# Two chunked linear-attention layers with quantised feed-forward projections over sequence tiles

A Trainium2 kernel in raw Bass, and a series of changes to it. Each change is traced through the code, then its result is given.

Each compute engine walks the same ordered list of steps and executes those it has code for: `PREPARE`, `FIRST` for tile 0, `BODY` in a loop over tiles 1 to `TILES - 2`, then `LAST` and `FINISH`. Every step outside `NO_BANK` owns one numbered unit, and unit `u` uses PSUM bank `u % BANKS`. TensorE's `take` waits on `empty` until the bank's previous unit has been evacuated, `read` waits on `full`, and `done` waits for the evacuation of a named unit. VectorE and ScalarE move banks into SBUF buffers such as `qk`, `scores` and `xqT`, Pool decays the running states and does part of the normalisation arithmetic, and the sync engine loads `xin` and `table` and stores `ffn`. Named semaphores such as `xhat`, `x3_ready`, `b_ready` and `out_free` order everything that does not go through a bank.

## The inputs

The reference program's inputs, by name, type and shape:

~~~text
L0_attn_a_x: float32 [4, 2048, 512]
L0_attn_a_Wq: float32 [512, 1024]
L0_attn_a_Wk: float32 [512, 1024]
L0_attn_a_Wv: float32 [512, 1024]
L0_attn_a_Wo: float32 [1024, 512]
L0_attn_a_bo: float32 [512]
L0_attn_b_q_w: float32 [512, 512]
L0_attn_b_k_w: float32 [512, 512]
L0_attn_b_v_w: float32 [512, 512]
L0_attn_b_Wq: float32 [16, 16, 32]
L0_attn_b_Wk: float32 [16, 16, 32]
L0_attn_b_g_w: float32 [256, 512]
L0_attn_b_g_b: float32 [256]
L0_attn_b_base_decay_logits: float32 [16, 16]
L0_attn_b_out_w: float32 [512, 512]
L0_attn_b_out_b: float32 [512]
L0_attn_b_ln_g: float32 [512]
L0_attn_b_ln_b: float32 [512]
L0_ffn_rhs: float32 [512, 512]
~~~

## The kernel

This version passes the check below. Parts that the changes do not touch are left out, as marked.

~~~python
from contextlib import ExitStack
import numpy as np
import concourse.bass as bass
from concourse import mybir
F32 = mybir.dt.float32
F16 = mybir.dt.float16
BF16 = mybir.dt.bfloat16
U32 = mybir.dt.uint32
ALU = mybir.AluOpType
ACT = mybir.ActivationFunctionType
AX_X = mybir.AxisListType.X
ABSMAX = bass.bass_isa.ReduceOp.absmax
P = 128
BATCH, SEQ, D = 4, 2048, 512
KD = D // P
T = 256
C = T // P
TILES = BATCH * SEQ // T
PER_SEQ = SEQ // T
HA, DA = 16, 64
PAIRS = HA // 2
VA = DA + 1
GROUPS = [(0, 1, 2), (3, 4, 5), (6, 7)]
INNER_A = HA * DA
KA = INNER_A // P
EPS_A = 0.001
HB, DB, R = 16, 32, 16
BB = HB * DB // P
HPB = HB // BB
MID = 64
LN_EPS = 1e-5
INT8_MAX = 127.0
MAGIC = 1.5 * 2.0 ** 23
PREPARE = ([("norm_a", c) for c in range(C)] + [("xT_a", c) for c in range(C)]
           + [("v_a", c, g) for c in range(C) for g in range(2)])
FINISH = [(n, 1, c) for c in range(C) for n in ("norm_f", "round_f", "qT_f", "mm_f")]
BODY = [("norm_f", 1, 0), ("qk_a", 0), ("qk_a", 1), ("qk_a", 2), ("norm_f", 1, 1), ("round_f", 1, 0),
        ("qk_a", 3), ("qk_a", 4), ("qT_f", 1, 0), ("mm_f", 1, 0), ("bias_a", 0), ("round_f", 1, 1), ("qk_a", 5),
        ("qT_f", 1, 1), ("qk_a", 6), ("mm_f", 1, 1), ("bias_a", 1), ("kt_a", 0, 0), ("s_a", 0, 0, 0),
        ("s_a", 0, 0, 1), ("qk_a", 7), ("s_a", 0, 1, 0), ("s_a", 0, 1, 1), ("kt_a", 0, 1), ("o_a", 0, 0),
        ("s_a", 0, 2, 0), ("s_a", 0, 2, 1), ("u_a", 0, 0), ("o_a", 0, 1), ("u_a", 0, 1), ("o_a", 0, 2),
        ("u_a", 0, 2), ("kt_a", 1, 0), ("s_a", 1, 0, 0), ("s_a", 1, 0, 1), ("kt_a", 1, 1), ("aT_a", 0, 0),
        ("aT_a", 0, 1), ("s_a", 1, 1, 0), ("s_a", 1, 1, 1), ("norm_a", 0), ("o_a", 1, 0), ("wo_a", 0),
        ("norm_f", 0, 0), ("round_f", 0, 0), ("s_a", 1, 2, 0), ("s_a", 1, 2, 1), ("xT_a", 0), ("o_a", 1, 1),
        ("u_a", 1, 0), ("u_a", 1, 1), ("o_a", 1, 2), ("norm_a", 1), ("u_a", 1, 2), ("keep_a",), ("qT_f", 0, 0),
        ("aT_a", 1, 0), ("v_a", 0, 0), ("mm_f", 0, 0), ("aT_a", 1, 1), ("v_a", 0, 1), ("norm_b", 0),
        ("wo_a", 1), ("xT_b", 0), ("xT_a", 1), ("norm_f", 0, 1), ("round_f", 0, 1), ("v_b", 0), ("g_b", 0),
        ("v_a", 1, 0), ("qT_f", 0, 1), ("v_a", 1, 1), ("mm_f", 0, 1), ("norm_b", 1), ("q_b", 0), ("q_b", 1),
        ("k_b", 0), ("k_b", 1), ("xT_b", 1), ("q2_b", 0), ("q2_b", 1), ("k2_b", 0), ("qr_b", 0), ("k2_b", 1),
        ("qr_b", 1), ("g_b", 1), ("kr_b", 0), ("v_b", 1), ("kT_b", 0), ("kr_b", 1), ("s_b", 0, 0),
        ("s_b", 0, 1), ("s_b", 0, 2), ("s_b", 0, 3), ("kT_b", 1), ("y_b", 0, 0), ("y_b", 0, 1), ("u_b", 0),
        ("s_b", 1, 0), ("s_b", 1, 1), ("out_b", 0), ("s_b", 1, 2), ("s_b", 1, 3), ("norm_o", 0), ("y_b", 1, 0),
        ("y_b", 1, 1), ("u_b", 1), ("out_b", 1), ("norm_o", 1)]
FIRST = [s for s in BODY if s not in FINISH]
LAST = [s for s in BODY if s not in PREPARE]
NO_BANK = ("norm_a", "norm_f", "round_f", "norm_b", "norm_o", "keep_a", "bias_a", "q2_b", "k2_b")
BANKS = 8
SETUP_UNITS = 25
def units(order):
    return [s for s in order if s[0] not in NO_BANK]
USES = len(units(BODY)) // BANKS
assert len(units(BODY)) % BANKS == 0
LEAD = [(PREPARE, -1, SETUP_UNITS), (FIRST, 0, SETUP_UNITS + len(units(PREPARE)))]
LOOP_UNITS = LEAD[1][2] + len(units(FIRST))
TAIL = [(LAST, TILES - 1, LOOP_UNITS + (TILES - 2) * len(units(BODY)))]
TAIL.append((FINISH, TILES, TAIL[0][2] + len(units(LAST))))
def hybrid_kernel(nc, x, Wq, Wk, Wv, Wo, bo, q_w, k_w, v_w, Wqr, Wkr, g_w, g_b, logits, out_w, out_b, ln_g, ln_b,
                  rhs, tables, out):
    ctx = ExitStack()
    with ctx:
        def sb(name, shape, dt=F32):
            return ctx.enter_context(nc.sbuf_tensor(name, shape, dt))
        def sem(name):
            return ctx.enter_context(nc.semaphore(name))
        wa = {n: (sb(f"w{n}_hi", [P, KD, INNER_A], F16), sb(f"w{n}_lo", [P, KD, INNER_A], F16)) for n in "qkv"}
        wo = (sb("wo_hi", [P, KA, D], F16), sb("wo_lo", [P, KA, D], F16))
        wb = {n: (sb(f"wb{n}_hi", [P, KD, D], F16), sb(f"wb{n}_lo", [P, KD, D], F16)) for n in "qkv"}
# ... lines 78 to 84 left out
        SQ, SK, SV, SO, SBQ, SBK, SBV, SBG = range(8)
# ... lines 86 to 131 left out
        def part(at, *shape):
            n = int(np.prod(shape))
            names = "abcd"[:len(shape)]
            return region[:, at:at + n].rearrange(f"p ({' '.join(names)}) -> p {' '.join(names)}",
                                                  **dict(zip(names, shape)))
        def halves(at, *shape):
            n = int(np.prod(shape)) // 2
            return region[:, at:at + n].bitcast(F16).rearrange("p (k t) -> p k t", k=shape[0])
# ... lines 140 to 165 left out
        ps = [ctx.enter_context(nc.psum_tensor(f"bank{i}", [P, 512], F32)) for i in range(BANKS)]
# ... lines 167 to 216 left out
        def after_setup(eng):
            for n in ready:
                eng.wait_ge(ready[n], 1)
        class Tile:
# ... lines 221 to 238 left out
            def take(self, *step):
                u = self.taken[self.unit[step] % BANKS] = self.unit[step]
                if u >= BANKS:
                    self.eng.wait_ge(empty[u % BANKS], self.use[u // BANKS])
                return ps[u % BANKS], full[u % BANKS]
            def bank(self, *step):
                u = self.unit[step]
                return ps[u % BANKS], full[u % BANKS]
            def read(self, *step):
                u = self.unit[step]
                self.eng.wait_ge(full[u % BANKS], self.use[u // BANKS + 1])
                return ps[u % BANKS], empty[u % BANKS]
            def done(self, *step):
                u = self.unit[step]
                if self.taken.get(u % BANKS, u) > u:
                    return
                self.eng.wait_ge(empty[u % BANKS], self.use[u // BANKS + 1])
        def run(eng, steps_of):
            def walk(t, order):
                steps = steps_of(t)
                for name, *at in order:
                    if name in steps:
                        steps[name](*at)
            for order, t, base in LEAD:
                walk(Tile(eng, order, t, base), order)
            with eng.Fori(1, TILES - 1) as it:
                walk(Tile(eng, BODY, it, LOOP_UNITS, True), BODY)
            for order, t, base in TAIL:
                walk(Tile(eng, order, t, base), order)
        NAT = [("q", Wq, SQ), ("k", Wk, SK), ("v", Wv, SV), ("o", Wo, SO)]
        TRN = [("bq", q_w, SBQ), ("bk", k_w, SBK), ("bv", v_w, SBV), ("g", g_w, SBG), ("out", out_w, None)]
        parts = {"q": wa["q"], "k": wa["k"], "v": wa["v"], "o": wo, "bq": wb["q"], "bk": wb["k"], "bv": wb["v"],
                 "g": wg}
        TASKS = NAT + TRN + [("rhs", rhs, None)]
        block = ctx.enter_context(nc.Block())
        @block.sync
        def _(sp):
            for row, src in ((bo_row, bo), (outb_row, out_b), (lng_row, ln_g), (lnb_row, ln_b), (gb_row, g_b)):
                sp.dma_start(row[:, :], src.rearrange("(a n) -> a n", a=1).to_broadcast([P, src.shape[0]]))\
                    .then_inc(s_row, 16)
            sp.wait_ge(s_zero, 2)
            for hl in range(HPB):
                for dst, src in ((0, Wqr), (2, Wkr)):
                    sp.dma_start(rank_n[32 * hl:32 * hl + R, dst, :, 32 * hl:32 * hl + DB],
                                 src.rearrange("(b l) r d -> l r b d", l=HPB)[hl]).then_inc(s_rank, 16)
                with nc.allow_non_contiguous_dma(reason="1 KB of logits"):
                    sp.dma_start(logit[32 * hl:32 * hl + R, :],
                                 logits.rearrange("(b l) r -> l r b", l=HPB)[hl]).then_inc(s_logit, 16)
            for n, (name, src, _) in enumerate(TASKS):
                if n >= 2:
                    sp.wait_ge(s_read, n - 1)
                rows = src.shape[0] // P
                sp.dma_start(stage[n % 2][:, 0:rows * src.shape[1]].rearrange("p (k n) -> p k n", k=rows),
                             src.rearrange("(k p) n -> p k n", p=P)).then_inc(s_load[n % 2], 16)
            for c in range(C):
                sp.dma_start(ffn[:, c, :], ln_b.rearrange("(a n) -> a n", a=1).to_broadcast([P, D]))\
                    .then_inc(out_free[c], 16)
            def load_x(t):
                sp.dma_start(xin[:, :, :], x[t].rearrange("(c p) d -> p c d", p=P)).then_inc(x_loaded, 16)
            def load_table(t):
                sp.dma_start(table[:, :], tables[t]).then_inc(table_loaded, 16)
            def store(t, counts):
                for c in range(C):
                    sp.wait_ge(out_ready, counts[c])
                    sp.dma_start(out[t][c * P:(c + 1) * P, :], ffn[:, c, :]).then_inc(out_free[c], 16)
            def next_loads(t, counts):
                sp.wait_ge(xhat["a"], counts[1])
                sp.wait_ge(xbias, counts[1])
                load_x(t)
                sp.wait_ge(x3_ready, counts[1])
                load_table(t)
            sp.wait_ge(kdec_used, 1)
            load_x(0)
            load_table(0)
            next_loads(1, [c + 1 for c in range(C)])
            with sp.Fori(1, TILES - 1) as it:
                prev = [sp.snap(it * C + (c + 1 - C)) for c in range(C)]
                counts = [sp.snap(it * C + (c + 1)) for c in range(C)]
                store(it - 1, prev)
                next_loads(it + 1, counts)
            for t in (TILES - 2, TILES - 1):
                store(t, [C * t + c + 1 for c in range(C)])
            for c in range(C):
                sp.wait_ge(out_free[c], 16 * (TILES + 1))
        @block.gpsimd
        def _(pool):
            pool.memset(scores[:, :, :], 0.0).then_inc(s_zero, 1)
            pool.memset(logit[:, :], 0.0).then_inc(s_zero, 1)
            pool.memset(ident[:, :], 0.0).then_inc(s_pool, 1)
            pool.memset(causal[:, :], 1.0).then_inc(s_pool, 1)
            pool.memset(blocks[:, :], 0.0).then_inc(s_pool, 1)
            pool.memset(zero[:, :], 0.0)
            pool.memset(half[:, :], -0.5)
            pool.memset(eps[:, :], LN_EPS)
            for g in range(2):
                pool.memset(state_a[:, g * PAIRS // 2:(g + 1) * PAIRS // 2, :], 0.0).then_inc(kept_a, 1)
            pool.memset(state_b[:, :, :], 0.0).then_inc(b_ready, 1)
            pool.wait_ge(s_pool, 3)
            pool.affine_select(out=ident[:, :], in_=ident[:, :], compare_op=ALU.not_equal, fill=1.0, base=0,
                               pattern=[[-1, P]], channel_multiplier=1).then_inc(s_pool, 1)
            pool.affine_select(out=causal[:, :], in_=causal[:, :], compare_op=ALU.is_ge, fill=0.0, base=0,
# ... lines 340 to 356 left out
            def steps_of(t):
                def inverse_std(n, c, counts):
                    pool.wait_ge(mv[n], counts[c])
                    pool.tensor_tensor(var_eps[:, c:c + 1], mean_var[:, c, 1:2], eps[:, :], ALU.add)\
                        .then_inc(ve[n], 1)
                    pool.wait_ge(ve[n], counts[c])
                    pool.tensor_tensor(rstd[:, c:c + 1], var_eps[:, c:c + 1], half[:, :], ALU.pow)\
                        .then_inc(rs[n], 1)
                def norm_a(c):
                    inverse_std("a", c, t.next)
                def bias_a(c):
                    if not t.first:
                        pool.wait_ge(out_ready, t.prev[c])
                    pool.wait_ge(x_loaded, t.dmas)
                    pool.tensor_tensor(xw[:, c, :], xin[:, c, :], bo_row[:, :], ALU.add).then_inc(xbias, 1)
                def keep_a():
                    t.done("u_a", 1, 2)
                    pool.wait_ge(table_loaded, t.dmas)
                    for g in range(2):
                        h = slice(g * PAIRS // 2, (g + 1) * PAIRS // 2)
                        pool.tensor_tensor(state_a[:, h, :], state_a[:, h, :],
                                           keep[:, :, None].to_broadcast([P, PAIRS // 2, 2 * VA]), ALU.mult)\
                            .then_inc(kept_a, 1)
                def norm_f(w, c):
                    inverse_std(f"f{w}", c, t.prev if w else t.chunk)
                def mm_f(w, c):
                    t.done("mm_f", w, c)
                    if w == 0:
                        pool.tensor_tensor(xw[:, c, :], xw[:, c, :], xh[:, c, :], ALU.add).then_inc(x2_ready, 1)
                    else:
                        pool.wait_ge(x3_ready, t.prev[c])
                        pool.tensor_tensor(ffn[:, c, :], xw[:, c, :], ffn[:, c, :], ALU.add).then_inc(out_ready, 1)
                def norm_b(c):
                    inverse_std("b", c, t.chunk)
                def xT_b(c):
                    t.read("xT_b", c)
                    pool.tensor_tensor(xh[:, c, :], xh[:, c, :], outb_row[:, :], ALU.add).then_inc(xh_bias, 1)
                def g_b(c):
                    pool.wait_ge(gate_ready, t.chunk[c])
                    pool.tensor_tensor(gate[:, c, :], gate[:, c, :], k_decay[:, :], ALU.mult)\
                        .then_inc(gate_k_ready, 1)
                def qr_b(i):
                    if i == 1:
                        t.read("qr_b", 1)
                        for c in range(C):
                            z = zero[:, :, None].to_broadcast([P, HB, DB - R])
                            pool.tensor_tensor(khat[:, c, :, R:DB], z, z, ALU.add).then_inc(pads_zero, 1)
                def u_b(c):
                    t.done("u_b", c)
                    pool.wait_ge(b_ready, t.chunk[c])
                    pool.tensor_tensor(state_b[:, :, :], state_b[:, :, :], u_tmp, ALU.add).then_inc(b_added, 1)
                    pool.wait_ge(b_added, t.chunk[c])
                    decay = pool.tensor_tensor(state_b[:, :, :], state_b[:, :, :],
                                               decay128[:, :, None].to_broadcast([P, BB, P]), ALU.mult)
                    if c < C - 1:
                        decay.then_inc(b_ready, 1)
                    else:
                        decay.then_inc(b_decayed, 1)
                        pool.wait_ge(b_decayed, t.tiles)
                        pool.tensor_tensor(state_b[:, :, :], state_b[:, :, :],
                                           keep[:, :, None].to_broadcast([P, BB, P]), ALU.mult)\
                            .then_inc(b_ready, 1)
                def norm_o(c):
                    inverse_std("o", c, t.chunk)
                    pool.wait_ge(xhat["o"], t.chunk[c])
                    pool.tensor_tensor(xh[:, c, :], xh[:, c, :], lng_row[:, :], ALU.mult).then_inc(lg_done, 1)
                    pool.wait_ge(lg_done, t.chunk[c])
                    pool.tensor_tensor(xh[:, c, :], xh[:, c, :], lnb_row[:, :], ALU.add).then_inc(lb_done, 1)
                    pool.wait_ge(lb_done, t.chunk[c])
                    pool.tensor_tensor(xw[:, c, :], xw[:, c, :], xh[:, c, :], ALU.add).then_inc(x3_ready, 1)
# ... lines 427 to 430 left out
        def _(pe):
            def transposes(bank, src, n, id_):
                for i in range(n):
                    last = nc.tensor.transpose(bank[:, i * P:(i + 1) * P], src(i), id_)
                return last
            unit = [0]
            def take():
                u = unit[0]
                unit[0] += 1
                if u >= BANKS:
                    pe.wait_ge(empty[u % BANKS], u // BANKS)
                return ps[u % BANKS], full[u % BANKS]
            pe.wait_ge(s_pool, 10)
            pe.wait_ge(rank_ready, 1)
            for j in range(4):
                bank, f = take()
                transposes(bank, lambda b: rank_n[:, j, b, :], BB, ident[:, :]).then_inc(f, 1)
            pe.wait_ge(kdec_ready, 1)
            bank, f = take()
            transposes(bank, lambda b: k_decay_t[:, b, :], BB, ident[:, :]).then_inc(f, 1)
            for n, (name, src, slot) in enumerate(TASKS):
                if name not in ("bq", "bk", "bv", "g", "out"):
# ... lines 453 to 456 left out
                for k in range(KD):
                    bank, f = take()
                    transposes(bank, lambda i: st[:, i, k * P:(k + 1) * P], rows, ident[:, :]).then_inc(f, 1)
            assert unit[0] == SETUP_UNITS
            after_setup(pe)
            def three_pass(o, a, b, first, last):
                nc.tensor.matmul(o, a[0], b[0], start=first, stop=False)
                nc.tensor.matmul(o, a[0], b[1], start=False, stop=False)
                return nc.tensor.matmul(o, a[1], b[0], start=False, stop=last)
            def steps_of(t):
                def x_part(k, s, hi=xT_hi, lo=xT_lo):
                    return hi[:, k, s], lo[:, k, s]
                def xa_part(k, s):
                    return x_part(k, s, xaT_hi, xaT_lo)
                def w_part(w, k, s):
                    return w[0][:, k, s], w[1][:, k, s]
                def tok(c):
                    return slice(c * P, (c + 1) * P)
                def xT_a(c):
                    bank, f = t.take("xT_a", c)
                    pe.wait_ge(xhat["a"], t.next[c])
                    transposes(bank, lambda k: ffn[:, c, k * P:(k + 1) * P], KD, ident[:, :]).then_inc(f, 1)
                def qk_a(m):
                    bank, f = t.take("qk_a", m)
                    for j, n in enumerate("qk"):
                        for k in range(KD):
                            last = three_pass(bank[:, j * T:(j + 1) * T], w_part(wa[n], k, tok(m)),
                                              xa_part(k, slice(0, T)), k == 0, k == KD - 1)
                    last.then_inc(f, 1)
                def v_a(c, g):
                    bank, f = t.take("v_a", c, g)
                    t.done("xT_a", c)
                    for k in range(KD):
                        last = three_pass(bank[:, :], xa_part(k, tok(c)), w_part(wa["v"], k, slice(g * 512, g * 512 + 512)),
                                          k == 0, k == KD - 1)
                    last.then_inc(f, 1)
                def kt_a(c, g):
                    bank, f = t.take("kt_a", c, g)
                    if c == 0:
                        t.done("qk_a", 4 * g + 3)
                    transposes(bank, lambda i: qk[:, 4 * g + i, 1, tok(c)], 4, ident[:, :]).then_inc(f, 1)
                def s_a(c, g, p):
                    bank, f = t.take("s_a", c, g, p)
                    if c == 0:
                        t.done("qk_a", GROUPS[g][-1])
                    h = slice(64 * p, 64 * p + 64)
                    for i, m in enumerate(GROUPS[g]):
                        last = nc.tensor.matmul(bank[:, i * P:(i + 1) * P], qk[h, m, 1, tok(c)], qk[h, m, 0, tok(c)],
                                                start=True, stop=True)
                    last.then_inc(f, 1)
                def o_a(c, g):
                    bank, f = t.take("o_a", c, g)
                    if c == 0:
                        pe.wait_ge(kept_a, t.chunk[1])
                    else:
                        t.done("u_a", 0, g)
                    for p in range(2):
                        t.done("s_a", c, g, p)
                    for i, m in enumerate(GROUPS[g]):
                        at = i * 2 * VA
                        nc.tensor.matmul(bank[:, at:at + 2 * VA], qk[:, m, 0, tok(c)], state_a[:, m, :],
                                         start=True, stop=False, skip_group_check=True)
                        for p in range(2):
                            last = nc.tensor.matmul(bank[:, at + p * VA:at + (p + 1) * VA],
                                                    scores[:, 2 * (g % 2) + p, i * P:(i + 1) * P],
                                                    va[:, c, 2 * m + p, :], start=False, stop=p == 1,
                                                    skip_group_check=True)
                    last.then_inc(f, 1)
                def u_a(c, g):
                    bank, f = t.take("u_a", c, g)
                    if g == 0:
# ... lines 528 to 533 left out
                    last.then_inc(f, 1)
                def aT_a(c, g):
                    bank, f = t.take("aT_a", c, g)
                    t.done("o_a", c, 1 if g == 0 else 2)
                    transposes(bank, lambda i: attn[:, (4 * g + i) * P:(4 * g + i + 1) * P], 4, ident[:, :])\
                        .then_inc(f, 1)
                def wo_a(c):
                    bank, f = t.take("wo_a", c)
                    for g in range(2):
                        t.done("aT_a", c, g)
                    for k in range(KA):
                        last = three_pass(bank[:, :], (aT_hi[:, k, :], aT_lo[:, k, :]), w_part(wo, k, slice(0, D)),
                                          k == 0, k == KA - 1)
                    last.then_inc(f, 1)
                def qT_f(w, c):
                    bank, f = t.take("qT_f", w, c)
                    pe.wait_ge(quantised[w], (t.prev if w else t.chunk)[c])
                    transposes(bank[:, 0:256].bitcast(BF16), lambda k: xq[:, c, k * P:(k + 1) * P], KD,
                               ident_b[:, :]).then_inc(f, 1)
                def mm_f(w, c):
                    bank, f = t.take("mm_f", w, c)
                    t.done("qT_f", w, c)
                    for k in range(KD):
                        last = nc.tensor.matmul(bank[:, :], xqT[:, k, :], rhs_q[:, k, :], start=k == 0,
                                                stop=k == KD - 1)
                    last.then_inc(f, 1)
                def xT_b(c):
                    bank, f = t.take("xT_b", c)
                    pe.wait_ge(xhat["b"], t.chunk[c])
                    transposes(bank, lambda k: xh[:, c, k * P:(k + 1) * P], KD, ident[:, :]).then_inc(f, 1)
                def qk_b(n, i, c):
                    if c == 0:
# ... lines 566 to 574 left out
                    if c > 0:
                        last.then_inc(f, 1)
                def v_b(c):
                    bank, f = t.take("v_b", c)
                    t.done("xT_b", c)
                    for k in range(KD):
                        last = three_pass(bank[:, :], x_part(k, tok(c)), w_part(wb["v"], k, slice(0, D)),
                                          k == 0, k == KD - 1)
                    last.then_inc(f, 1)
                def g_b(c):
                    bank, f = t.take("g_b", c)
                    t.done("xT_b", c)
                    for k in range(KD):
                        last = three_pass(bank[:, 0:HB * R], x_part(k, tok(c)), w_part(wg, k, slice(0, HB * R)),
                                          k == 0, k == KD - 1)
                    last.then_inc(f, 1)
                def kr_b(c):
                    bank, f = t.take("kr_b", c)
                    for i in range(2):
# ... lines 594 to 600 left out
                    last.then_inc(f, 1)
                def qr_b(i):
                    bank, f = t.take("qr_b", i)
                    t.done("q_b", i)
                    for b in range(2):
                        for j in range(2):
                            last = nc.tensor.matmul(bank[:, b * T:(b + 1) * T], rankq[:, j, 2 * i + b, :],
                                                    rot[:, 0, j, 2 * i + b, :], start=j == 0, stop=j == 1)
                    last.then_inc(f, 1)
                def kT_b(c):
                    bank, f = t.take("kT_b", c)
                    t.done("kr_b", c)
                    pe.wait_ge(pads_zero, t.chunk[c])
                    transposes(bank, lambda b: khat[:, c, HPB * b:HPB * b + HPB, :].rearrange("p h e -> p (h e)"),
                               BB, ident[:, :]).then_inc(f, 1)
                def s_b(c, l):
                    bank, f = t.take("s_b", c, l)
                    if l == 0:
# ... lines 619 to 625 left out
                    last.then_inc(f, 1)
                def y_b(c, i):
                    bank, f = t.take("y_b", c, i)
                    t.done("v_b", c)
                    pe.wait_ge(b_ready, t.chunk[c])
                    for j in range(2):
                        nc.tensor.matmul(bank[:, j * P:(j + 1) * P], state_b[:, 2 * i + j, :], qh[:, 2 * i + j, tok(c)],
# ... lines 633 to 641 left out
                    last.then_inc(f, 1)
                def u_b(c):
                    bank, f = t.take("u_b", c)
                    for b in range(BB):
                        last = nc.tensor.matmul(bank[:, b * P:(b + 1) * P],
                                                khat[:, c, HPB * b:HPB * b + HPB, :].rearrange("p h e -> p (h e)"),
                                                vb[:, c, b * P:(b + 1) * P], start=True, stop=True)
                    last.then_inc(f, 1)
                def out_b(c):
                    bank, f = t.take("out_b", c)
                    for i in range(2):
                        t.done("y_b", c, i)
                    for k in range(KD):
                        last = nc.tensor.matmul(bank[:, :], yT[:, c, k, :], wout[:, k, :], start=k == 0,
                                                stop=k == KD - 1)
                    last.then_inc(f, 1)
# ... lines 658 to 664 left out
        def _(act):
# ... lines 666 to 683 left out
                            .then_inc(w_hi, 1)
                        u += 1
            act.wait_ge(w_hi, 4 + 4 * KD)
            nc.scalar.activation(row_scale[:, 0:1], ident[:, 0:1], ACT.Copy).then_inc(ready["act"], 1)
            after_setup(act)
            def steps_of(t):
                def xT(n, c, hi):
                    bank, _ = t.read(n, c)
                    nc.scalar.activation(hi[:, :, c * P:(c + 1) * P], bank[:, :].rearrange("p (k t) -> p k t", k=KD),
                                         ACT.Copy).then_inc(hi_done[n], 1)
                def v_a(c, g):
                    bank, e = t.read("v_a", c, g)
                    nc.scalar.activation(va[:, c, 8 * g:8 * g + 8, 0:DA], bank[:, :].rearrange("p (h e) -> p h e", h=8),
                                         ACT.Copy).then_inc(e, 1)
                def kt_a(c, g):
                    bank, e = t.read("kt_a", c, g)
                    nc.scalar.activation(ktok[:, g * 512:(g + 1) * 512], bank[:, :], ACT.Copy).then_inc(e, 1)
                def aT_a(c, g):
                    bank, _ = t.read("aT_a", c, g)
                    nc.scalar.activation(aT_hi[:, 4 * g:4 * g + 4, :], bank[:, :].rearrange("p (k t) -> p k t", k=4),
                                         ACT.Copy).then_inc(hi_done[f"aT_a{g}"], 1)
                def round_f(w, c):
                    act.wait_ge(shifted[w], (t.prev if w else t.chunk)[c])
                    nc.scalar.activation(xq[:, c, :], xh[:, c, :], ACT.Copy, bias=-MAGIC).then_inc(quantised[w], 1)
                def qT_f(w, c):
                    bank, e = t.read("qT_f", w, c)
                    nc.scalar.activation(xqT[:, :, :].rearrange("p k t -> p (k t)"), bank[:, 0:256].bitcast(BF16),
                                         ACT.Copy).then_inc(e, 1)
                def v_b(c):
                    bank, e = t.read("v_b", c)
                    nc.scalar.activation(vb[:, c, :], bank[:, :], ACT.Copy, scale=unscale[:, SBV:SBV + 1])\
                        .then_inc(e, 1)
                def g_b(c):
                    t.done("g_b", c)
                    nc.scalar.activation(gate[:, c, :], gate[:, c, :], ACT.Sigmoid).then_inc(gate_ready, 1)
                def kT_b(c):
                    bank, e = t.read("kT_b", c)
                    nc.scalar.activation(khT[:, c, :, :].rearrange("p b s -> p (b s)"), bank[:, :], ACT.Copy)\
                        .then_inc(e, 1)
                def y_b(c, i):
                    bank, e = t.read("y_b", c, i)
                    nc.scalar.activation(yT[:, c, 2 * i:2 * i + 2, :].rearrange("p k t -> p (k t)"), bank[:, 0:2 * P],
                                         ACT.Copy).then_inc(e, 1)
                return dict(xT_a=lambda c: xT("xT_a", c, xaT_hi), v_a=v_a, kt_a=kt_a, aT_a=aT_a, round_f=round_f, qT_f=qT_f,
                            xT_b=lambda c: xT("xT_b", c, xT_hi), v_b=v_b, g_b=g_b, kT_b=kT_b, y_b=y_b)
            run(act, steps_of)
        @block.vector
        def _(dve):
            steps_done = [0]
            def link(ins):
                steps_done[0] += 1
                ins.then_inc(s_dve, 1)
                dve.wait_ge(s_dve, steps_done[0])
            def powers_of(table, squares):
                link(nc.vector.memset(table[:, :, 0:1], 1.0))
                for n in range(7):
                    w = 1 << n
                    link(nc.vector.tensor_tensor(table[:, :, w:2 * w], table[:, :, 0:w],
                                                 squares[:, n, :, None].to_broadcast([P, BB, w]), ALU.mult))
                    link(nc.vector.tensor_tensor(squares[:, n + 1, :], squares[:, n, :], squares[:, n, :], ALU.mult))
            dve.wait_ge(s_exp, 1)
            link(nc.vector.tensor_scalar(squares_i[:, 0, :], squares_i[:, 0, :], 1.0, None, ALU.add))
            link(nc.vector.reciprocal(squares_d[:, 0, :], squares_i[:, 0, :]))
            powers_of(pow_d, squares_d)
            powers_of(pow_i, squares_i)
# ... lines 749 to 826 left out
            def steps_of(t):
                def heads(v, n, w):
                    return v.rearrange("p (h w) -> p h w", h=n, w=w)
                def normalise(n, c, src, dst, counts):
                    nc.vector.bn_stats(stats[:, c, :], src).then_inc(stat[n], 1)
                    dve.wait_ge(stat[n], counts[c])
                    nc.vector.tensor_copy(carrier[:, :], eps[:, :])
                    nc.vector.bn_aggr(mean_var[:, c, :], stats[:, c, :]).then_inc(mv[n], 1)
                    dve.wait_ge(mv[n], counts[c])
                    dve.wait_ge(rs[n], counts[c])
                    nc.vector.tensor_scalar(dst, src, mean_var[:, c, 0:1], rstd[:, c:c + 1], ALU.subtract, ALU.mult)\
                        .then_inc(xhat[n], 1)
                def norm_a(c):
                    if c == 0:
                        dve.wait_ge(x_loaded, t.next_dmas)
                    dve.wait_ge(out_free[c], 16 if t.first else t.dmas)
                    normalise("a", c, xin[:, c, :], ffn[:, c, :], t.next)
                def low_part(n, c, hi, lo, counts):
                    bank, e = t.read(n, c)
                    dve.wait_ge(hi_done[n], counts[c])
                    s = slice(c * P, (c + 1) * P)
                    nc.vector.tensor_tensor(lo[:, :, s], heads(bank[:, :], KD, P), hi[:, :, s], ALU.subtract)\
                        .then_inc(e, 1)
                def qk_a(m):
                    bank, e = t.read("qk_a", m)
                    nc.vector.tensor_scalar(qk[:, m, 0, :], bank[:, 0:T], 0.0, eps_q[:, :], ALU.max, ALU.add)
                    nc.vector.tensor_scalar(qk[:, m, 1, :], bank[:, T:2 * T], 0.0, eps_k[:, :], ALU.max, ALU.add)\
                        .then_inc(e, 1)
                def s_a(c, g, p):
                    bank, e = t.read("s_a", c, g, p)
                    n = len(GROUPS[g])
                    nc.vector.tensor_tensor(heads(scores[:, 2 * (g % 2) + p, 0:n * P], n, P),
                                            heads(bank[:, 0:n * P], n, P),
                                            causal[:, None, :].to_broadcast([P, n, P]), ALU.mult).then_inc(e, 1)
                def o_a(c, g):
                    bank, e = t.read("o_a", c, g)
                    n = 2 * len(GROUPS[g])
                    o = heads(bank[:, 0:n * VA], n, VA)
                    nc.vector.reciprocal(recip_d[:, g, 0:n], o[:, :, DA]).then_inc(rd[g], 1)
                    dve.wait_ge(rd[g], t.chunk[c])
                    at = 2 * GROUPS[g][0] * DA
                    nc.vector.tensor_tensor(heads(attn[:, at:at + n * DA], n, DA), o[:, :, 0:DA],
                                            recip_d[:, g, 0:n, None].to_broadcast([P, n, DA]), ALU.mult).then_inc(e, 1)
                def u_a(c, g):
                    bank, e = t.read("u_a", c, g)
                    if c == 0:
# ... lines 873 to 881 left out
                    last.then_inc(e, 1)
                def aT_a(c, g):
                    bank, e = t.read("aT_a", c, g)
                    dve.wait_ge(hi_done[f"aT_a{g}"], t.chunk[c])
                    k = slice(4 * g, 4 * g + 4)
                    nc.vector.tensor_tensor(aT_lo[:, k, :], heads(bank[:, :], 4, P), aT_hi[:, k, :], ALU.subtract)\
                        .then_inc(e, 1)
                def wo_a(c):
                    bank, e = t.read("wo_a", c)
                    dve.wait_ge(xbias, t.chunk[c])
                    nc.vector.scalar_tensor_tensor(xw[:, c, :], bank[:, :], unscale_vo[:, :], xw[:, c, :],
                                                   ALU.mult, ALU.add).then_inc(e, 1)
                def norm_f(w, c):
                    counts = t.prev if w else t.chunk
                    if w == 0:
                        t.done("wo_a", c)
                    else:
                        dve.wait_ge(x3_ready, counts[c])
                    n, at = f"f{w}", slice(c, c + 1)
                    normalise(n, c, xw[:, c, :], xh[:, c, :], counts)
                    dve.wait_ge(xhat[n], counts[c])
                    nc.vector.tensor_reduce(amax[:, at], xh[:, c, :], AX_X, ALU.max, apply_absolute_value=True)\
                        .then_inc(am[w], 1)
                    dve.wait_ge(am[w], counts[c])
                    nc.vector.tensor_scalar(row_scale[:, at], amax[:, at], 1e-12, 1.0 / INT8_MAX, ALU.max, ALU.mult)\
                        .then_inc(rsc[w], 1)
                    dve.wait_ge(rsc[w], counts[c])
                    nc.vector.reciprocal(inv_scale[:, at], row_scale[:, at]).then_inc(isc[w], 1)
                    dve.wait_ge(isc[w], counts[c])
                    nc.vector.tensor_scalar(xh[:, c, :], xh[:, c, :], inv_scale[:, at], MAGIC, ALU.mult, ALU.add)\
                        .then_inc(shifted[w], 1)
                def mm_f(w, c):
                    bank, e = t.read("mm_f", w, c)
                    to = ffn if w else xh
                    if t.final:
                        dve.wait_ge(out_free[c], 16 * TILES)
                    nc.vector.scalar_tensor_tensor(to[:, c, :], bank[:, :], row_scale[:, c:c + 1], rs_row[:, :],
                                                   ALU.mult, ALU.mult).then_inc(e, 1)
                def norm_b(c):
                    dve.wait_ge(x2_ready, t.chunk[c])
                    normalise("b", c, xw[:, c, :], xh[:, c, :], t.chunk)
# ... lines 923 to 931 left out
                def g_b(c):
                    bank, e = t.read("g_b", c)
                    nc.vector.scalar_tensor_tensor(gate[:, c, :], bank[:, 0:HB * R], unscale[:, SBG:SBG + 1],
                                                   gb_row[:, :], ALU.mult, ALU.add).then_inc(e, 1)
                def kr_b(c):
                    bank, e = t.read("kr_b", c)
                    dve.wait_ge(gate_k_ready, t.chunk[c])
                    nc.vector.tensor_tensor(khat[:, c, :, 0:R], heads(bank[:, 0:HB * R], HB, R),
                                            heads(gate[:, c, :], HB, R), ALU.mult).then_inc(e, 1)
                def qr_b(i):
                    bank, e = t.read("qr_b", i)
                    b = slice(2 * i, 2 * i + 2)
                    nc.vector.tensor_tensor(qh[:, b, :].rearrange("p b (c t) -> p b c t", c=C),
                                            bank[:, :].rearrange("p (b c t) -> p b c t", b=2, c=C),
                                            q_decay[:, b, None, :].to_broadcast([P, 2, C, P]), ALU.mult)\
                        .then_inc(e, 1)
                def s_b(c, l):
                    bank, e = t.read("s_b", c, l)
                    if c > 0 and l == 0:
                        t.read("y_b", c - 1, 1)
                    nc.vector.tensor_tensor(heads(scores[:, l, :], BB, P), heads(bank[:, :], BB, P),
                                            causal[:, None, :].to_broadcast([P, BB, P]), ALU.mult).then_inc(e, 1)
                def u_b(c):
                    bank, e = t.read("u_b", c)
                    nc.vector.tensor_tensor(u_tmp, heads(bank[:, :], BB, P),
                                            blocks[:, None, :].to_broadcast([P, BB, P]), ALU.mult).then_inc(e, 1)
                def out_b(c):
                    bank, e = t.read("out_b", c)
                    dve.wait_ge(xh_bias, t.chunk[c])
                    nc.vector.tensor_tensor(xh[:, c, :], bank[:, :], xh[:, c, :], ALU.add).then_inc(e, 1)
                def norm_o(c):
                    t.done("out_b", c)
                    normalise("o", c, xh[:, c, :], xh[:, c, :], t.chunk)
# ... lines 965 to 984 left out
_INS = ["L0_attn_a_x", "L0_attn_a_Wq", "L0_attn_a_Wk", "L0_attn_a_Wv", "L0_attn_a_Wo", "L0_attn_a_bo",
# ... lines 986 to 988 left out
def kernel(**inputs):
# ... lines 990 to 993 left out
    for name in _INS:
# ... lines 995 to 998 left out
        args.append(nc.dram_tensor(f"in_{name}", a.shape, mybir.dt.from_np(a.dtype), kind="ExternalInput").ap())
    arrays["in_tables"] = rope_tables()
    args.append(nc.dram_tensor("in_tables", arrays["in_tables"].shape, F32, kind="ExternalInput").ap())
    out = nc.dram_tensor("out_0", (TILES, T, D), F32, kind="ExternalOutput").ap()
# ... lines 1003 to 1006 left out
~~~

## The check

Each version is built for the chip and then run in the instruction-level simulator with its race detector on. The run must end, and the outputs must be finite and agree with the reference within bounds. A version can fail by a data race (a PSUM bank conflict among them), a semaphore race, a deadlock, NaN or inf, wrong values, a read of memory that it has not written, or a refusal by the build. The simulator fills memory that was never written with NaN and refuses most reads of bytes that still belong to an earlier tile.

## Change 1, to the kernel above

~~~diff
--- before.py
+++ after.py
@@ -34,23 +34,25 @@
 PREPARE = ([("norm_a", c) for c in range(C)] + [("xT_a", c) for c in range(C)]
            + [("v_a", c, g) for c in range(C) for g in range(2)])
 FINISH = [(n, 1, c) for c in range(C) for n in ("norm_f", "round_f", "qT_f", "mm_f")]
-BODY = [("norm_f", 1, 0), ("qk_a", 0), ("qk_a", 1), ("qk_a", 2), ("norm_f", 1, 1), ("round_f", 1, 0),
-        ("qk_a", 3), ("qk_a", 4), ("qT_f", 1, 0), ("mm_f", 1, 0), ("bias_a", 0), ("round_f", 1, 1), ("qk_a", 5),
-        ("qT_f", 1, 1), ("qk_a", 6), ("mm_f", 1, 1), ("bias_a", 1), ("kt_a", 0, 0), ("s_a", 0, 0, 0),
-        ("s_a", 0, 0, 1), ("qk_a", 7), ("s_a", 0, 1, 0), ("s_a", 0, 1, 1), ("kt_a", 0, 1), ("o_a", 0, 0),
-        ("s_a", 0, 2, 0), ("s_a", 0, 2, 1), ("u_a", 0, 0), ("o_a", 0, 1), ("u_a", 0, 1), ("o_a", 0, 2),
-        ("u_a", 0, 2), ("kt_a", 1, 0), ("s_a", 1, 0, 0), ("s_a", 1, 0, 1), ("kt_a", 1, 1), ("aT_a", 0, 0),
-        ("aT_a", 0, 1), ("s_a", 1, 1, 0), ("s_a", 1, 1, 1), ("norm_a", 0), ("o_a", 1, 0), ("wo_a", 0),
-        ("norm_f", 0, 0), ("round_f", 0, 0), ("s_a", 1, 2, 0), ("s_a", 1, 2, 1), ("xT_a", 0), ("o_a", 1, 1),
-        ("u_a", 1, 0), ("u_a", 1, 1), ("o_a", 1, 2), ("norm_a", 1), ("u_a", 1, 2), ("keep_a",), ("qT_f", 0, 0),
-        ("aT_a", 1, 0), ("v_a", 0, 0), ("mm_f", 0, 0), ("aT_a", 1, 1), ("v_a", 0, 1), ("norm_b", 0),
-        ("wo_a", 1), ("xT_b", 0), ("xT_a", 1), ("norm_f", 0, 1), ("round_f", 0, 1), ("v_b", 0), ("g_b", 0),
-        ("v_a", 1, 0), ("qT_f", 0, 1), ("v_a", 1, 1), ("mm_f", 0, 1), ("norm_b", 1), ("q_b", 0), ("q_b", 1),
-        ("k_b", 0), ("k_b", 1), ("xT_b", 1), ("q2_b", 0), ("q2_b", 1), ("k2_b", 0), ("qr_b", 0), ("k2_b", 1),
-        ("qr_b", 1), ("g_b", 1), ("kr_b", 0), ("v_b", 1), ("kT_b", 0), ("kr_b", 1), ("s_b", 0, 0),
-        ("s_b", 0, 1), ("s_b", 0, 2), ("s_b", 0, 3), ("kT_b", 1), ("y_b", 0, 0), ("y_b", 0, 1), ("u_b", 0),
-        ("s_b", 1, 0), ("s_b", 1, 1), ("out_b", 0), ("s_b", 1, 2), ("s_b", 1, 3), ("norm_o", 0), ("y_b", 1, 0),
-        ("y_b", 1, 1), ("u_b", 1), ("out_b", 1), ("norm_o", 1)]
+BODY = [("norm_f", 1, 0), ("qk_a", 0), ("qk_a", 1), ("qk_a", 2), ("norm_f", 1, 1), ("round_f", 1, 0), ("qk_a", 3),
+        ("qT_f", 1, 0), ("qk_a", 4), ("mm_f", 1, 0), ("bias_a", 0), ("round_f", 1, 1), ("qk_a", 5), ("qT_f", 1, 1), ("qk_a", 6),
+        ("mm_f", 1, 1),
+        ("bias_a", 1), ("kt_a", 0, 0), ("s_a", 0, 0, 0), ("s_a", 0, 0, 1), ("qk_a", 7),
+        ("s_a", 0, 1, 0), ("s_a", 0, 1, 1), ("kt_a", 0, 1),
+        ("o_a", 0, 0), ("s_a", 0, 2, 0), ("s_a", 0, 2, 1), ("u_a", 0, 0), ("o_a", 0, 1), ("u_a", 0, 1),
+        ("o_a", 0, 2), ("u_a", 0, 2),
+        ("kt_a", 1, 0), ("s_a", 1, 0, 0), ("s_a", 1, 0, 1), ("kt_a", 1, 1), ("aT_a", 0, 0), ("aT_a", 0, 1),
+        ("s_a", 1, 1, 0), ("s_a", 1, 1, 1), ("norm_a", 0), ("o_a", 1, 0), ("wo_a", 0), ("norm_f", 0, 0), ("round_f", 0, 0),
+        ("s_a", 1, 2, 0), ("s_a", 1, 2, 1), ("xT_a", 0), ("o_a", 1, 1), ("u_a", 1, 0), ("u_a", 1, 1),
+        ("norm_a", 1), ("o_a", 1, 2), ("u_a", 1, 2), ("keep_a",), ("qT_f", 0, 0),
+        ("aT_a", 1, 0), ("v_a", 0, 0), ("mm_f", 0, 0), ("aT_a", 1, 1), ("v_a", 0, 1), ("norm_b", 0), ("wo_a", 1), ("xT_b", 0), ("xT_a", 1),
+        ("norm_f", 0, 1), ("round_f", 0, 1), ("v_b", 0), ("g_b", 0), ("v_a", 1, 0), ("qT_f", 0, 1), ("v_a", 1, 1),
+        ("mm_f", 0, 1), ("norm_b", 1),
+        ("q_b", 0), ("q_b", 1), ("k_b", 0), ("k_b", 1), ("xT_b", 1),
+        ("q2_b", 0), ("q2_b", 1), ("k2_b", 0), ("qr_b", 0), ("k2_b", 1), ("qr_b", 1), ("g_b", 1), ("kr_b", 0),
+        ("v_b", 1), ("kT_b", 0), ("kr_b", 1), ("s_b", 0, 0), ("s_b", 0, 1), ("s_b", 0, 2), ("s_b", 0, 3),
+        ("kT_b", 1), ("y_b", 0, 0), ("y_b", 0, 1), ("u_b", 0), ("s_b", 1, 0), ("s_b", 1, 1), ("out_b", 0), ("s_b", 1, 2), ("s_b", 1, 3), ("norm_o", 0),
+        ("y_b", 1, 0), ("y_b", 1, 1), ("u_b", 1), ("out_b", 1), ("norm_o", 1)]
 FIRST = [s for s in BODY if s not in FINISH]
 LAST = [s for s in BODY if s not in PREPARE]
 NO_BANK = ("norm_a", "norm_f", "round_f", "norm_b", "norm_o", "keep_a", "bias_a", "q2_b", "k2_b")
@@ -301,21 +303,23 @@
                 for c in range(C):
                     sp.wait_ge(out_ready, counts[c])
                     sp.dma_start(out[t][c * P:(c + 1) * P, :], ffn[:, c, :]).then_inc(out_free[c], 16)
-            def next_loads(t, counts):
+            def next_loads(t, counts, after):
                 sp.wait_ge(xhat["a"], counts[1])
                 sp.wait_ge(xbias, counts[1])
                 load_x(t)
                 sp.wait_ge(x3_ready, counts[1])
+                sp.wait_ge(b_ready, after)
                 load_table(t)
             sp.wait_ge(kdec_used, 1)
             load_x(0)
             load_table(0)
-            next_loads(1, [c + 1 for c in range(C)])
+            next_loads(1, [c + 1 for c in range(C)], C + 1)
             with sp.Fori(1, TILES - 1) as it:
                 prev = [sp.snap(it * C + (c + 1 - C)) for c in range(C)]
                 counts = [sp.snap(it * C + (c + 1)) for c in range(C)]
+                after = sp.snap(it * C + (C + 1))
                 store(it - 1, prev)
-                next_loads(it + 1, counts)
+                next_loads(it + 1, counts, after)
             for t in (TILES - 2, TILES - 1):
                 store(t, [C * t + c + 1 for c in range(C)])
             for c in range(C):
@@ -497,8 +501,6 @@
                     transposes(bank, lambda i: qk[:, 4 * g + i, 1, tok(c)], 4, ident[:, :]).then_inc(f, 1)
                 def s_a(c, g, p):
                     bank, f = t.take("s_a", c, g, p)
-                    if c == 0:
-                        t.done("qk_a", GROUPS[g][-1])
                     h = slice(64 * p, 64 * p + 64)
                     for i, m in enumerate(GROUPS[g]):
                         last = nc.tensor.matmul(bank[:, i * P:(i + 1) * P], qk[h, m, 1, tok(c)], qk[h, m, 0, tok(c)],
~~~

The change reorders several `BODY` steps, adds a `b_ready` wait before `load_table`, and drops `s_a`'s wait on `qk_a`. Two things are to be checked: whether `b_ready` reaches `after` in every tile without depending on that table load, and whether in `FIRST` the `qk` writes for pairs 3 to 5 are ordered before `s_a(0, 1, p)`.

`b_ready` gets 1 from the memset of `state_b` and 1 from each `u_b`. After tile `it` it stands at 1 + 2(`it` + 1), which is `it * C + (C + 1)`; for tile 0 that is 3. The increment that reaches it is in `u_b(1)`, which precedes `norm_o(1)` in Pool's order, and `x3_ready`, already awaited one line earlier, comes from `norm_o(1)`. The new wait therefore needs nothing that the earlier wait did not need. This place holds.

In `FIRST`, which drops the `FINISH` steps, `qk_a(0)` to `qk_a(6)` take units 31 to 37, `kt_a(0, 0)` 38, `s_a(0, 0, p)` 39 and 40, `qk_a(7)` 41, `s_a(0, 1, 0)` 42 and `kt_a(0, 1)` 44. Unit 42 waits in bank 2 for unit 34, `qk_a(3)`, and `kt_a(0, 0)` waits for the same unit.

The matmul for `m = 4` then reads pair 4 of `qk`, which VectorE writes when it evacuates unit 35 from bank 3. The waits that would cover it stand in units 43 and 44, behind this read. The read is a data race.

Verdict: it fails with a data race.

Result: the version failed with a data race.

~~~text
RaceCondition: Single-core race (core 0)
READ(region) without proper synchronization with prior op WRITE(region) which is DVE instruction #144, but this READ is only synchronized with DVE instructions through #143.
Prior Instruction I-4288 : DVE TensorScalarPtr wait:S[bank3_full]>=5 out=[dt.float32@region_set+2048:[[9248, 128], [1, 256]]] in=[dt.float32@bank3_set:[[512, 128], [1, 256]], 0, dt.float32@eps_q_set:[[1, 128], [1, 1]]] op0=AluOpType.max reverse0=False op1=AluOpType.add reverse1=False apply_transpose=False is_tensor_scalar_addr=False is_scalar_tensor_tensor=False is_tensor_tensor_scan=False negate_second_output=False 
[cut]
~~~

## Change 2, to the kernel above

~~~diff
--- before.py
+++ after.py
@@ -34,23 +34,25 @@
 PREPARE = ([("norm_a", c) for c in range(C)] + [("xT_a", c) for c in range(C)]
            + [("v_a", c, g) for c in range(C) for g in range(2)])
 FINISH = [(n, 1, c) for c in range(C) for n in ("norm_f", "round_f", "qT_f", "mm_f")]
-BODY = [("norm_f", 1, 0), ("qk_a", 0), ("qk_a", 1), ("qk_a", 2), ("norm_f", 1, 1), ("round_f", 1, 0),
-        ("qk_a", 3), ("qk_a", 4), ("qT_f", 1, 0), ("mm_f", 1, 0), ("bias_a", 0), ("round_f", 1, 1), ("qk_a", 5),
-        ("qT_f", 1, 1), ("qk_a", 6), ("mm_f", 1, 1), ("bias_a", 1), ("kt_a", 0, 0), ("s_a", 0, 0, 0),
-        ("s_a", 0, 0, 1), ("qk_a", 7), ("s_a", 0, 1, 0), ("s_a", 0, 1, 1), ("kt_a", 0, 1), ("o_a", 0, 0),
-        ("s_a", 0, 2, 0), ("s_a", 0, 2, 1), ("u_a", 0, 0), ("o_a", 0, 1), ("u_a", 0, 1), ("o_a", 0, 2),
-        ("u_a", 0, 2), ("kt_a", 1, 0), ("s_a", 1, 0, 0), ("s_a", 1, 0, 1), ("kt_a", 1, 1), ("aT_a", 0, 0),
-        ("aT_a", 0, 1), ("s_a", 1, 1, 0), ("s_a", 1, 1, 1), ("norm_a", 0), ("o_a", 1, 0), ("wo_a", 0),
-        ("norm_f", 0, 0), ("round_f", 0, 0), ("s_a", 1, 2, 0), ("s_a", 1, 2, 1), ("xT_a", 0), ("o_a", 1, 1),
-        ("u_a", 1, 0), ("u_a", 1, 1), ("o_a", 1, 2), ("norm_a", 1), ("u_a", 1, 2), ("keep_a",), ("qT_f", 0, 0),
-        ("aT_a", 1, 0), ("v_a", 0, 0), ("mm_f", 0, 0), ("aT_a", 1, 1), ("v_a", 0, 1), ("norm_b", 0),
-        ("wo_a", 1), ("xT_b", 0), ("xT_a", 1), ("norm_f", 0, 1), ("round_f", 0, 1), ("v_b", 0), ("g_b", 0),
-        ("v_a", 1, 0), ("qT_f", 0, 1), ("v_a", 1, 1), ("mm_f", 0, 1), ("norm_b", 1), ("q_b", 0), ("q_b", 1),
-        ("k_b", 0), ("k_b", 1), ("xT_b", 1), ("q2_b", 0), ("q2_b", 1), ("k2_b", 0), ("qr_b", 0), ("k2_b", 1),
-        ("qr_b", 1), ("g_b", 1), ("kr_b", 0), ("v_b", 1), ("kT_b", 0), ("kr_b", 1), ("s_b", 0, 0),
-        ("s_b", 0, 1), ("s_b", 0, 2), ("s_b", 0, 3), ("kT_b", 1), ("y_b", 0, 0), ("y_b", 0, 1), ("u_b", 0),
-        ("s_b", 1, 0), ("s_b", 1, 1), ("out_b", 0), ("s_b", 1, 2), ("s_b", 1, 3), ("norm_o", 0), ("y_b", 1, 0),
-        ("y_b", 1, 1), ("u_b", 1), ("out_b", 1), ("norm_o", 1)]
+BODY = [("norm_f", 1, 0), ("qk_a", 0), ("qk_a", 1), ("qk_a", 2), ("norm_f", 1, 1), ("round_f", 1, 0), ("qk_a", 3),
+        ("qT_f", 1, 0), ("qk_a", 4), ("mm_f", 1, 0), ("bias_a", 0), ("round_f", 1, 1), ("qk_a", 5), ("qT_f", 1, 1), ("qk_a", 6),
+        ("mm_f", 1, 1),
+        ("bias_a", 1), ("kt_a", 0, 0), ("s_a", 0, 0, 0), ("s_a", 0, 0, 1), ("qk_a", 7),
+        ("s_a", 0, 1, 0), ("s_a", 0, 1, 1), ("kt_a", 0, 1),
+        ("o_a", 0, 0), ("s_a", 0, 2, 0), ("s_a", 0, 2, 1), ("u_a", 0, 0), ("o_a", 0, 1), ("u_a", 0, 1),
+        ("o_a", 0, 2), ("u_a", 0, 2),
+        ("kt_a", 1, 0), ("s_a", 1, 0, 0), ("s_a", 1, 0, 1), ("kt_a", 1, 1), ("aT_a", 0, 0), ("aT_a", 0, 1),
+        ("s_a", 1, 1, 0), ("s_a", 1, 1, 1), ("norm_a", 0), ("o_a", 1, 0), ("wo_a", 0), ("norm_f", 0, 0), ("round_f", 0, 0),
+        ("s_a", 1, 2, 0), ("s_a", 1, 2, 1), ("xT_a", 0), ("o_a", 1, 1), ("u_a", 1, 0), ("u_a", 1, 1),
+        ("norm_a", 1), ("o_a", 1, 2), ("u_a", 1, 2), ("keep_a",), ("qT_f", 0, 0),
+        ("aT_a", 1, 0), ("v_a", 0, 0), ("mm_f", 0, 0), ("aT_a", 1, 1), ("v_a", 0, 1), ("norm_b", 0), ("wo_a", 1), ("xT_b", 0), ("xT_a", 1),
+        ("norm_f", 0, 1), ("round_f", 0, 1), ("v_b", 0), ("g_b", 0), ("v_a", 1, 0), ("qT_f", 0, 1), ("v_a", 1, 1),
+        ("mm_f", 0, 1), ("norm_b", 1),
+        ("q_b", 0), ("q_b", 1), ("k_b", 0), ("k_b", 1), ("xT_b", 1),
+        ("q2_b", 0), ("q2_b", 1), ("k2_b", 0), ("qr_b", 0), ("k2_b", 1), ("qr_b", 1), ("g_b", 1), ("kr_b", 0),
+        ("v_b", 1), ("kT_b", 0), ("kr_b", 1), ("s_b", 0, 0), ("s_b", 0, 1), ("s_b", 0, 2), ("s_b", 0, 3),
+        ("kT_b", 1), ("y_b", 0, 0), ("y_b", 0, 1), ("u_b", 0), ("s_b", 1, 0), ("s_b", 1, 1), ("out_b", 0), ("s_b", 1, 2), ("s_b", 1, 3), ("norm_o", 0),
+        ("y_b", 1, 0), ("y_b", 1, 1), ("u_b", 1), ("out_b", 1), ("norm_o", 1)]
 FIRST = [s for s in BODY if s not in FINISH]
 LAST = [s for s in BODY if s not in PREPARE]
 NO_BANK = ("norm_a", "norm_f", "round_f", "norm_b", "norm_o", "keep_a", "bias_a", "q2_b", "k2_b")
@@ -301,21 +303,23 @@
                 for c in range(C):
                     sp.wait_ge(out_ready, counts[c])
                     sp.dma_start(out[t][c * P:(c + 1) * P, :], ffn[:, c, :]).then_inc(out_free[c], 16)
-            def next_loads(t, counts):
+            def next_loads(t, counts, after):
                 sp.wait_ge(xhat["a"], counts[1])
                 sp.wait_ge(xbias, counts[1])
                 load_x(t)
                 sp.wait_ge(x3_ready, counts[1])
+                sp.wait_ge(b_ready, after)
                 load_table(t)
             sp.wait_ge(kdec_used, 1)
             load_x(0)
             load_table(0)
-            next_loads(1, [c + 1 for c in range(C)])
+            next_loads(1, [c + 1 for c in range(C)], C + 1)
             with sp.Fori(1, TILES - 1) as it:
                 prev = [sp.snap(it * C + (c + 1 - C)) for c in range(C)]
                 counts = [sp.snap(it * C + (c + 1)) for c in range(C)]
+                after = sp.snap(it * C + (C + 1))
                 store(it - 1, prev)
-                next_loads(it + 1, counts)
+                next_loads(it + 1, counts, after)
             for t in (TILES - 2, TILES - 1):
                 store(t, [C * t + c + 1 for c in range(C)])
             for c in range(C):
~~~

The change moves a few `BODY` steps, among them `qT_f(1, 0)` ahead of `qk_a(4)`, and adds a `b_ready` wait before `load_table`. Two things are to be checked: whether `quantised[1]` can reach the count that `qT_f(1, 0)` awaits without any later TensorE unit, and whether `b_ready` reaches `after` in every tile without depending on that table load.

`norm_f(1, 0)` is the first entry of `BODY`. VectorE waits there for `x3_ready` from the previous tile's `norm_o(0)` and for `rs` from Pool, whose own `norm_f(1, 0)` needs only `mv` from another engine; it then increments `shifted[1]`. ScalarE's dictionary has no `norm_f` or `qk_a`, so `round_f(1, 0)` is its first step, and it increments `quantised[1]`. No bank of this tile enters that chain. `qT_f(1, 0)` is unit 4 and reuses the bank of the previous walk's fourth-last unit, `y_b(1, 0)`, which ScalarE evacuates before `round_f(1, 0)`. So TensorE waits for nothing behind itself. VectorE's `norm_a(1)`, now ahead of `o_a(1, 2)`, waits on other engines for `out_free[1]` and for Pool's `rs`; neither needs `o_a(1, 2)`.

The memset gives `b_ready` 1 and each `u_b` adds 1, so after tile `it` it is 1 + 2(`it` + 1) = `it * C + (C + 1)`, exactly `after`; tile 0 gives 3. `u_b(1)` waits on its bank, `b_ready`, `b_added` and `b_decayed`, and precedes `norm_o(1)` on Pool. The `x3_ready` wait just above already depends on Pool passing `u_b(1)`, so the new wait closes no circle through `load_table`.

Verdict: it passes the check.

Result: the version passed the check.

## Change 3, on top of change 2

~~~diff
--- before.py
+++ after.py
@@ -33,20 +33,19 @@
 MAGIC = 1.5 * 2.0 ** 23
 PREPARE = ([("norm_a", c) for c in range(C)] + [("xT_a", c) for c in range(C)]
            + [("v_a", c, g) for c in range(C) for g in range(2)])
-FINISH = [(n, 1, c) for c in range(C) for n in ("norm_f", "round_f", "qT_f", "mm_f")]
-BODY = [("norm_f", 1, 0), ("qk_a", 0), ("qk_a", 1), ("qk_a", 2), ("norm_f", 1, 1), ("round_f", 1, 0), ("qk_a", 3),
-        ("qT_f", 1, 0), ("qk_a", 4), ("mm_f", 1, 0), ("bias_a", 0), ("round_f", 1, 1), ("qk_a", 5), ("qT_f", 1, 1), ("qk_a", 6),
-        ("mm_f", 1, 1),
+FINISH = [(n, 1, c) for c in range(C) for n in ("norm_f", "qT_f", "mm_f")]
+BODY = [("norm_f", 1, 0), ("qk_a", 0), ("qk_a", 1), ("qk_a", 2), ("norm_f", 1, 1), ("qk_a", 3), ("qk_a", 4),
+        ("qT_f", 1, 0), ("qk_a", 5), ("mm_f", 1, 0), ("bias_a", 0), ("qT_f", 1, 1), ("qk_a", 6), ("mm_f", 1, 1),
         ("bias_a", 1), ("kt_a", 0, 0), ("s_a", 0, 0, 0), ("s_a", 0, 0, 1), ("qk_a", 7),
-        ("s_a", 0, 1, 0), ("s_a", 0, 1, 1), ("kt_a", 0, 1),
+        ("kt_a", 0, 1), ("s_a", 0, 1, 0), ("s_a", 0, 1, 1),
         ("o_a", 0, 0), ("s_a", 0, 2, 0), ("s_a", 0, 2, 1), ("u_a", 0, 0), ("o_a", 0, 1), ("u_a", 0, 1),
         ("o_a", 0, 2), ("u_a", 0, 2),
         ("kt_a", 1, 0), ("s_a", 1, 0, 0), ("s_a", 1, 0, 1), ("kt_a", 1, 1), ("aT_a", 0, 0), ("aT_a", 0, 1),
-        ("s_a", 1, 1, 0), ("s_a", 1, 1, 1), ("norm_a", 0), ("o_a", 1, 0), ("wo_a", 0), ("norm_f", 0, 0), ("round_f", 0, 0),
-        ("s_a", 1, 2, 0), ("s_a", 1, 2, 1), ("xT_a", 0), ("o_a", 1, 1), ("u_a", 1, 0), ("u_a", 1, 1),
-        ("norm_a", 1), ("o_a", 1, 2), ("u_a", 1, 2), ("keep_a",), ("qT_f", 0, 0),
-        ("aT_a", 1, 0), ("v_a", 0, 0), ("mm_f", 0, 0), ("aT_a", 1, 1), ("v_a", 0, 1), ("norm_b", 0), ("wo_a", 1), ("xT_b", 0), ("xT_a", 1),
-        ("norm_f", 0, 1), ("round_f", 0, 1), ("v_b", 0), ("g_b", 0), ("v_a", 1, 0), ("qT_f", 0, 1), ("v_a", 1, 1),
+        ("s_a", 1, 1, 0), ("s_a", 1, 1, 1), ("norm_a", 0), ("o_a", 1, 0), ("wo_a", 0), ("norm_f", 0, 0),
+        ("s_a", 1, 2, 0), ("s_a", 1, 2, 1), ("xT_a", 0), ("u_a", 1, 0), ("o_a", 1, 1), ("u_a", 1, 1),
+        ("norm_a", 1), ("qT_f", 0, 0), ("o_a", 1, 2), ("mm_f", 0, 0), ("u_a", 1, 2), ("keep_a",),
+        ("aT_a", 1, 0), ("v_a", 0, 0), ("aT_a", 1, 1), ("norm_b", 0), ("wo_a", 1), ("xT_b", 0), ("xT_a", 1),
+        ("norm_f", 0, 1), ("v_a", 0, 1), ("v_b", 0), ("g_b", 0), ("v_a", 1, 0), ("qT_f", 0, 1), ("v_a", 1, 1),
         ("mm_f", 0, 1), ("norm_b", 1),
         ("q_b", 0), ("q_b", 1), ("k_b", 0), ("k_b", 1), ("xT_b", 1),
         ("q2_b", 0), ("q2_b", 1), ("k2_b", 0), ("qr_b", 0), ("k2_b", 1), ("qr_b", 1), ("g_b", 1), ("kr_b", 0),
@@ -55,7 +54,7 @@
         ("y_b", 1, 0), ("y_b", 1, 1), ("u_b", 1), ("out_b", 1), ("norm_o", 1)]
 FIRST = [s for s in BODY if s not in FINISH]
 LAST = [s for s in BODY if s not in PREPARE]
-NO_BANK = ("norm_a", "norm_f", "round_f", "norm_b", "norm_o", "keep_a", "bias_a", "q2_b", "k2_b")
+NO_BANK = ("norm_a", "norm_f", "norm_b", "norm_o", "keep_a", "bias_a", "q2_b", "k2_b")
 BANKS = 8
 SETUP_UNITS = 25
 def units(order):
@@ -308,7 +307,6 @@
                 sp.wait_ge(xbias, counts[1])
                 load_x(t)
                 sp.wait_ge(x3_ready, counts[1])
-                sp.wait_ge(b_ready, after)
                 load_table(t)
             sp.wait_ge(kdec_used, 1)
             load_x(0)
@@ -501,8 +499,6 @@
                     transposes(bank, lambda i: qk[:, 4 * g + i, 1, tok(c)], 4, ident[:, :]).then_inc(f, 1)
                 def s_a(c, g, p):
                     bank, f = t.take("s_a", c, g, p)
-                    if c == 0:
-                        t.done("qk_a", GROUPS[g][-1])
                     h = slice(64 * p, 64 * p + 64)
                     for i, m in enumerate(GROUPS[g]):
                         last = nc.tensor.matmul(bank[:, i * P:(i + 1) * P], qk[h, m, 1, tok(c)], qk[h, m, 0, tok(c)],
@@ -706,7 +702,7 @@
                     bank, _ = t.read("aT_a", c, g)
                     nc.scalar.activation(aT_hi[:, 4 * g:4 * g + 4, :], bank[:, :].rearrange("p (k t) -> p k t", k=4),
                                          ACT.Copy).then_inc(hi_done[f"aT_a{g}"], 1)
-                def round_f(w, c):
+                def norm_f(w, c):
                     act.wait_ge(shifted[w], (t.prev if w else t.chunk)[c])
                     nc.scalar.activation(xq[:, c, :], xh[:, c, :], ACT.Copy, bias=-MAGIC).then_inc(quantised[w], 1)
                 def qT_f(w, c):
@@ -728,7 +724,7 @@
                     bank, e = t.read("y_b", c, i)
                     nc.scalar.activation(yT[:, c, 2 * i:2 * i + 2, :].rearrange("p k t -> p (k t)"), bank[:, 0:2 * P],
                                          ACT.Copy).then_inc(e, 1)
-                return dict(xT_a=lambda c: xT("xT_a", c, xaT_hi), v_a=v_a, kt_a=kt_a, aT_a=aT_a, round_f=round_f, qT_f=qT_f,
+                return dict(xT_a=lambda c: xT("xT_a", c, xaT_hi), v_a=v_a, kt_a=kt_a, aT_a=aT_a, norm_f=norm_f, qT_f=qT_f,
                             xT_b=lambda c: xT("xT_b", c, xT_hi), v_b=v_b, g_b=g_b, kT_b=kT_b, y_b=y_b)
             run(act, steps_of)
         @block.vector
~~~

The change reorders `BODY`, runs ScalarE's `round_f` work under `norm_f`, and drops the `b_ready` wait before `load_table` and `s_a`'s wait on `qk_a`. Two things are to be checked: whether `x3_ready` orders `u_b(1)`'s read of `keep` before `load_table` overwrites `table`, and whether the `kt_a` waits order every `qk` write before the `s_a` matmuls that read it.

`BODY` still ends with `("u_b", 1), ("out_b", 1), ("norm_o", 1)`, so Pool issues the multiply by `keep` before the add in `norm_o(1)` that increments `x3_ready` to 2(t + 1). `next_loads` waits for exactly that count: 2 for tile 0, `it * C + 2` in the loop. By the Trainium skill (GPSIMD Engine Reference) a Pool instruction completes only when all eight cores have finished their share, and each core takes instructions in order. Each core has read `keep` before `x3_ready` rises, so `load_table` comes after the read without the `b_ready` wait.

In `FIRST`, `qk_a(0)` to `qk_a(6)` are units 31 to 37, `kt_a(0, 0)` 38, `qk_a(7)` 41, `kt_a(0, 1)` 42 and `s_a(0, 1, p)` 43 and 44. `kt_a(0, 0)` waits for `qk_a(3)`, covering pairs 0 to 2 for `s_a(0, 0, p)`. `kt_a(0, 1)` waits for `qk_a(7)`, covering all eight pairs for groups 1 and 2, since VectorE's queue is strict FIFO.

In `BODY`, `kt_a(0, 0)` is unit 11 and `qk_a(3)` unit 3, one bank, so `take` makes the first wait; `kt_a(0, 1)`, unit 15, waits for unit 14, `qk_a(7)`. ScalarE's wait in `norm_f(1, 1)` now precedes its `qT_f(1, 0)`; in VectorE's order `norm_f(1, 1)` follows `norm_f(1, 0)` and `qk_a(0)` to `qk_a(2)`, which need no ScalarE step of this tile, so no circle closes.

Verdict: it passes the check.

Result: the version passed the check.
